# A change to a kernel

A Trainium2 kernel in raw Bass. Each change is traced through the code before it is run; then its result is given, and at the end why.

## The inputs

From the reference program:

~~~python
kernel_name = 'mk_adaln_d1_jaxref_r8_d39bb7'
~~~

The reference program's inputs, by name, type and shape:

~~~text
L0_attn_x: float32 [4, 1024, 128]
L0_attn_w_qkv: float32 [384, 128]
L0_attn_w_proj: float32 [128, 128]
L0_attn_b_proj: float32 [128]
L0_ffn_g1: float32 [128]
L0_ffn_g2: float32 [128]
L0_ffn_wq: float32 [128, 1024]
L0_ffn_wk: float32 [128, 256]
L0_ffn_wv: float32 [128, 256]
L0_ffn_wo: float32 [1024, 128]
L0_ffn_router_w: float32 [128, 8]
L0_ffn_router_b: float32 [8]
L0_ffn_w1: float32 [8, 128, 256]
L0_ffn_w2: float32 [8, 128, 256]
L0_ffn_w3: float32 [8, 256, 128]
L0_c: float32 [4, 128]
L0_wmod: float32 [128, 768]
~~~

## The kernel

This version passes the check below. Parts that the changes do not touch are left out, as marked.

~~~python
from contextlib import ExitStack
import numpy as np
import concourse.bass as bass
from concourse import mybir
F32 = mybir.dt.float32
F16 = mybir.dt.float16
BF16 = mybir.dt.bfloat16
I32 = mybir.dt.int32
U32 = mybir.dt.uint32
ALU = mybir.AluOpType
ACT = mybir.ActivationFunctionType
AX = mybir.AxisListType
P = 128
B, S, D = 4, 1024, 128
NT = S // P
HKV, G, HD = 4, 4, 64
E, HID = 8, 256
TOPK = 2
CAP = B * S // 8
NTOK = B * S
NTT = NTOK // P
WQK = 2 * 2 * P + 2 * HD + HD
W_K = 4 * P
W_V = W_K + 2 * HD
SLOTS = 8
ETILES = 40
ROUNDS = ETILES // SLOTS
WE = 2 * HID + 2 * D
DW = D + 1
LN_EPS, RMS_EPS = 1e-5, 1e-6
A_SCALE = float(1.0 / np.sqrt(8.0).astype(np.float32))
NKV = B * HKV
OBANK = [range(0, 3), range(3, 6), range(6, 8)]
BLOCKS = [(j, i) for bank in OBANK for j in range(NT) for i in bank if i >= j]
SPH = len(BLOCKS) // 4
SPR = G * SPH
VW = 2 * HD + 2
def segments(c):
    out = []
    for at, (j, i) in enumerate(BLOCKS[4 * c:4 * c + 4]):
        if out and out[-1][0] == j and out[-1][1] + out[-1][2] == i:
            out[-1][2] += 1
        else:
            out.append([j, i, 1, at])
    return out
PIECES = [(i, h) for i in range(NT - 1, -1, -1) for h in range(i // 4 + 1)]
READER = {"max": "V", "row": "A", "k": "V", "v": "V", "q": "V", "r": "V", "turn": "A", "out": "V"}
def reader(entry):
    return READER[entry[0]]
PROJ = {6: ("k", 0), 7: ("k", 1), 8: ("q", 0, 0), 9: ("r", 0, 0), 10: ("q", 0, 1), 11: ("r", 0, 1), 12: ("v",),
        14: ("q", 1, 0), 15: ("r", 1, 0), 16: ("q", 1, 1), 17: ("r", 1, 1)}
OUTP = {18: ("turn", 0), 20: ("turn", 1), 22: ("turn", 2), 24: ("turn", 3), 25: ("out", 0), 34: ("out", 1)}
SUM_AT = {9: 0, 13: 1, 18: 2}
HIGH_AT = {11: 0, 15: 1, 20: 2}
LOW_AT = {12: 0, 17: 1, 21: 2}
def side_work(first, last):
    steps = []
    for s in range(SPR):
        h, c = divmod(s, SPH)
        now = []
        maxima = not (last and h == G - 1)
        if c < 6 and maxima:
            now += [("max", h, *PIECES[2 * c + n]) for n in range(2)]
        if not last and s in PROJ:
            now.append(PROJ[s])
        if not first and s in OUTP:
            now.append(OUTP[s])
        if c == 6 and maxima:
            now.append(("row", h))
        steps.append(now)
    return steps
PROLOGUE = [PROJ[s] for s in sorted(PROJ)] + [("max", G - 1, *p) for p in PIECES] + [("row", G - 1)]
EPILOGUE = [OUTP[s] for s in sorted(OUTP)]
def count(entries, eng=None):
    return sum(1 for e in entries if eng is None or reader(e) == eng)
HIGH_AFTER = {("r", 0, 0): 0, ("v",): 1, ("r", 1, 1): 2}
NORM_AFTER = {("k", 1): 2, ("r", 0, 0): 3, ("v",): 4, ("r", 1, 1): 5}
LOW_V = [s for s in range(SPR) if s % SPH in (1, 5, 7)]
def lows(it, s, eng):
    mine = [k for k in range(SPR) if (k in LOW_V) == (eng == "V")]
    return it * len(mine) + sum(1 for k in mine if k < s)
def flat(steps):
    return [e for st in steps for e in st]
def start(it, eng=None):
    if isinstance(it, int) and it == 0:
        return count(PROLOGUE, eng)
    if isinstance(it, int) and it == NKV:
        return start(NKV - 1, eng) + count(flat(side_work(False, True)), eng)
    return it * count(flat(side_work(False, False)), eng) + (count(PROLOGUE, eng) - count(EPILOGUE, eng))
SB = 3
assert all(count(w) % SB == 0 for w in (PROLOGUE, flat(side_work(True, False)), flat(side_work(False, False))))
class Steps:
    def __init__(self, widths):
        self.width = widths
        self.chunks = []
        self.first = []
        for s, w in enumerate(widths):
            self.first.append(len(self.chunks))
            for lo in range(0, w, 4):
                self.chunks.append((s, lo, min(4, w - lo)))
        self.first.append(len(self.chunks))
        self.n = len(widths)
        self.nchunks = len(self.chunks)
    def emptied(self, c, bank):
        return (c + 1 - bank) // 2
def build(nc, x, cT, wmod, w_qkvT, w_projT, b_proj, g1, g2, w_kv, w_o, router_w, router_b, w_exp, consts,
          cos_t, sin_t, out):
    ctx = ExitStack()
    with ctx:
        def sb(name, shape, dt=F32):
            return ctx.enter_context(nc.sbuf_tensor(name, shape, dt))
        def sem(name):
            return ctx.enter_context(nc.semaphore(name))
        rows_in = nc.dram_tensor("rows_in", [ETILES * P, DW], F32).ap()
        xnT_d = nc.dram_tensor("xnT_d", [B, P, 2, S], F16).ap()
        w_d = nc.dram_tensor("w_d", [HKV, P, 2, WQK], F16).ap()
        rows_out = nc.dram_tensor("rows_out", [NTOK + ETILES * P, D], F32).ap()
        psS = ctx.enter_context(nc.psum_tensor("psS", [P, 2, 1024], F32))
        psT = ctx.enter_context(nc.psum_tensor("psT", [P, 2, 512], F32))
        psO = ctx.enter_context(nc.psum_tensor("psO", [P, 2, 512], F32))
        score_banks = [psS[:, 0, 0:512], psS[:, 0, 512:1024]]
        out_banks = [psS[:, 1, 0:512], psS[:, 1, 512:1024], psO[:, 0, :]]
        side_banks = [psT[:, 0, :], psT[:, 1, :], psO[:, 1, :]]
        psTf = psT[:, :, :].rearrange("p a b -> p (a b)")
# ... lines 125 to 138 left out
        earlier = sb("earlier", [P, P], BF16)
# ... lines 140 to 153 left out
        def carve(words, restart=False):
            if restart:
                taken[0] = 0
            a = arena[:, taken[0]:taken[0] + words]
            taken[0] += words
            assert taken[0] <= 27 * S, taken[0]
            return a
        def tiles(a, n=D):
            return a.rearrange("p (j d) -> p j d", d=n)
# ... lines 163 to 177 left out
        def half16(words):
            return carve(words).bitcast(F16)
# ... lines 180 to 191 left out
        xs = half16(2 * S).rearrange("p (r a n) -> p r a n", r=2, a=2)
        att = carve(4 * S).rearrange("p (r j n) -> p r j n", r=2, j=NT)
        wexp_all = carve(SLOTS * WE, True).rearrange("p (k n) -> p k n", k=SLOTS)
        exp_xs = carve(SLOTS * DW)
# ... lines 196 to 201 left out
        NE = NTT * E
# ... lines 203 to 224 left out
        wo = sb("wo", [P, 2, 2 * D])
        vb = sb("vb", [P, 2, NT, VW], F16)
        pmax = sb("pmax", [P, 2, NT, 2])
        hmax = sb("hmax", [P, 2, NT])
        hrow = sb("hrow", [NT, 2, P], F16)
        oinv = sb("oinv", [P, NT])
        x1 = sb("x1", [P, B, NT, D])
        hres = sb("hres", [P, B, NT, D])
        wsplit = hres[:, :, :, :].rearrange("p b j d -> p (b j d)").bitcast(F16)[:, 0:2 * HKV * WQK].rearrange(
            "p (h a n) -> p h a n", h=HKV, a=2)
        expert = sb("expert", [P, B, NT])
        wy = sb("wy", [P, B, NT])
        wx = sb("wx", [P, B, NT])
        st4 = sb("st4", [P, B, 2, NT])
        rstd4 = sb("rstd4", [P, B, NT])
        sm1, sm2 = sb("sm1", [P, NTT]), sb("sm2", [P, NTT])
        row_sum16 = sb("row_sum16", [P, B * 16], BF16)
        carry = sb("carry", [P, B, 16])
        ohm16 = sb("ohm16", [P, NTT * E], BF16)
        ntile, tend, base = (sb(n, [P, E]) for n in ("ntile", "tend", "base"))
        past7, slotf = sb("past7", [P, ETILES]), sb("slotf", [P, NTT])
        back = sb("back", [P, SLOTS], U32)
        slot = sb("slot", [P, NTT], U32)
        texp = sb("texp", [1, ETILES], I32)
        late_in = sem("late_in")
        const_in, mod_e, mod_lhs, mod_mm, mod_cp, vec = (sem("const_in"), sem("mod_e"), sem("mod_lhs"),
                                                         sem("mod_mm"), sem("mod_cp"), sem("vec"))
        xnat_in, xrow_in = sem("xnat_in"), sem("xrow_in")
        n1_V, n1_P, n1_t, n1_T = sem("norm1_vec"), sem("norm1_pool"), sem("norm1_turned"), sem("norm1_T")
        n2_V, n2_P, n2_t, n2_T = sem("norm2_vec"), sem("norm2_pool"), sem("norm2_turned"), sem("norm2_T")
        a_qkv, a_qkv_cp = sem("a_qkv"), sem("a_qkv_cp")
        a_proj, a_proj_used = sem("a_proj"), sem("a_proj_used")
        wo_in, loads_in = [sem("wo_in0"), sem("wo_in1")], [sem("loads_in0"), sem("loads_in1")]
        xn_out, xn_hi, xn_lo = sem("xn_out"), sem("xn_high"), sem("xn_low")
        wraw_in, w_hi, w_lo, w_out = sem("wraw_in"), sem("w_high"), sem("w_low"), sem("w_out")
        waited = sem("waited")
        projected, wo_used = sem("projected"), sem("wo_used")
        side_full, side_V, side_A = sem("side_full"), sem("side_read_vec"), sem("side_read_act")
        r_sum, r_hi, r_lo, qk_in = sem("rotated"), sem("high_halves"), sem("low_halves"), sem("qk_in")
        max_ready, row_in = sem("max_ready"), sem("row_in")
        b_hi, lo_V, lo_P, b_read, v_hi = (sem("high_probs"), sem("low_probs_vec"), sem("low_probs_pool"),
                                          sem("outputs_read"), sem("high_values"))
        b_scores, b_exp, b_out, b_sum, b_norm, ones_set = (sem("b_scores"), sem("b_exp"), sem("b_out"), sem("b_sum"),
                                                           sem("b_norm"), sem("ones_set"))
        rt_var, rt_rstd, rt_ready, rt_t, rt_T, rt_mm, rt_d, rt_e, rt_sum, rt_cnt = (sem(n) for n in (
            "rt_var", "rt_rstd", "rt_ready", "rt_turned", "rt_T", "rt_logits", "rt_diff", "rt_exp", "rt_row_sums", "rt_counts"))
        vecc, veck, vecr = sem("vecc"), sem("veck"), sem("vecr")
        class Att:
            def __init__(self, n):
                self.S, self.M, self.E, self.T, self.TA, self.TV, self.PV = (sem(f"{n}_{w}") for w in (
                    "scores", "max", "exp", "turned", "turned_act", "turned_vec", "pv"))
        attA = Att("a")
        a_onorm, rsum_ready, plan, final = sem("a_onorm"), sem("rsum_ready"), sem("plan"), sem("final")
        e_z, e_oh, e_rank, e_slot = sem("e_z"), sem("e_one_hot"), sem("e_ranks"), sem("e_slot")
        scat = sem("scat")
        weighted, fin_P = sem("weighted"), sem("fin_pool")
        slot_in = [sem(f"slot_in{k}") for k in range(SLOTS)]
        m_xT, m_xTc, m_ab, m_a, m_u, m_h, m_y, m_yc = (sem(n) for n in (
            "m_xT", "m_xTc", "m_ab", "m_a", "m_u", "m_h", "m_y", "m_yc"))
        m_out = [sem(f"m_out{k}") for k in range(SLOTS)]
        gath = [sem(f"gathered{b}") for b in range(B)]
        fin, out_done, zero_in, fill_ready = sem("fin"), sem("out_done"), sem("zero_in"), sem("fill_ready")
        stepsA = Steps([NT] * NT)
        N1V, N1P, N2V, N2P = 6, 4, 9, 9
        NCONST, NLATE = 3, 9
        block = ctx.enter_context(nc.Block())
        def bc_mod(b, k):
            return mod[:, b, k * D:(k + 1) * D].unsqueeze(1).to_broadcast([P, NT, D])
        def bc_tok(stat):
            return stat.unsqueeze(2).to_broadcast([P, NT, D])
        def bc_row(v):
            return v.unsqueeze(1).to_broadcast([P, NT, D])
        def m_w(k):
            return wexp_all[:, k, :]
        def m_xs(k):
            return exp_xs[:, k * DW:k * DW + D]
        def psE(k):
            return psS[:, k // 2, (k % 2) * 512:(k % 2) * 512 + 512]
        @block.sync
        def _(sp):
            def load_nat(b):
                sp.dma_start(x_nat[:, :, :], x[b].rearrange("(j p) e -> p j e", p=P)).then_inc(xnat_in, 16)
            def load_row(b):
                sp.dma_start(x_row, x[b].rearrange("(p j) e -> p j e", p=P)).then_inc(xrow_in, 16)
# ... lines 309 to 322 left out
            def load_round(it, p):
                sp.dma_start(xs[:, p, :, :], xnT_d[it // HKV]).then_inc(loads_in[p], 16)
                sp.dma_start(wkv[:, p, :, :], w_d[it % HKV]).then_inc(loads_in[p], 16)
            def load_wo(it, p):
                sp.dma_start(wo[:, p, :], w_o[it % HKV]).then_inc(wo_in[p], 16)
            def spread_qk(n, p):
                def move(dst, src):
                    sp.dma_start(dst, src).then_inc(qk_in, 16)
# ... lines 331 to 340 left out
            def spread_q_low(n, p):
                sp.wait_ge(r_lo, 3 * n + 3)
                for h in range(2):
                    sp.dma_start(qA[0:HD, p, h::2, :], qlo[HD * h:HD * h + HD, :, :]).then_inc(qk_in, 16)
            def spread_row(read, p, g):
                sp.wait_ge(side_A, read)
                sp.dma_start(qB[HD:HD + 1, p, g, :].rearrange("o (i t) -> o i t", t=P),
                             hrow[:, g % 2, :]).then_inc(row_in, 16)
# ... lines 349 to 353 left out
            for b in range(B):
# ... lines 355 to 357 left out
                if b < B - 1:
                    sp.wait_ge(n2_P, N2P * b + 2)
                    load_row(b + 1)
                else:
                    sp.wait_ge(w_out, 16)
                    sp.wait_ge(xn_out, 16 * (B - 2))
# ... lines 364 to 375 left out
            def round_loads(it, p, first, last, ahead):
# ... lines 377 to 380 left out
                def row_of(h):
                    return start(it, "A") + work.index(("row", h)) + 1
                spread_row(row_of(0), p, 1)
                spread_row(row_of(1), p, 2)
                if not last:
                    spread_qk(it + 1, 1 - p)
                spread_row(row_of(2), p, 3)
                if not last:
                    spread_q_low(it + 1, 1 - p)
                    spread_row(row_of(3), 1 - p, 0)
                if not first and not last:
                    sp.wait_ge(wo_used, it)
                    load_wo(it + 1, 1 - p)
            round_loads(0, 0, True, False, True)
            with sp.Fori(1, NKV - 3, 2) as it:
                round_loads(it, 1, False, False, True)
                round_loads(it + 1, 0, False, False, True)
            round_loads(NKV - 3, 1, False, False, True)
            round_loads(NKV - 2, 0, False, False, False)
            round_loads(NKV - 1, 1, False, True, False)
            sp.wait_ge(e_slot, 1)
            sp.wait_ge(scat, 16 * NTT)
            def load_tile(k, u):
                e = sp.value_load(texp[0:1, bass.ds(u, 1)], min_val=0, max_val=E - 1)
                sp.dma_start(m_w(k), w_exp[bass.ds(e, 1)].rearrange("o p n -> (o p) n")).then_inc(slot_in[k], 16)
                sp.dma_start(exp_xs[:, k * DW:(k + 1) * DW], rows_in[bass.ds(u * P, P), :]).then_inc(slot_in[k], 16)
# ... lines 407 to 416 left out
            for b in range(B):
                if b < 2:
                    sp.wait_ge(fin_P, b + 1)
                else:
                    sp.wait_ge(fin, b - 1)
                sp.dma_start(out[b].rearrange("(p j) e -> p j e", p=P), yg[b]).then_inc(out_done, 16)
            sp.wait_ge(out_done, 16 * B)
        @block.gpsimd
        def _(pool):
# ... lines 426 to 433 left out
            def power(dst, st):
                return pool.tensor_tensor(dst[:, :], st[:, 3, :], mhalf, ALU.pow)
            def norm1(c, part):
                if part == 0:
                    pool.wait_ge(n1_V, N1V * c + 3)
                    pool.tensor_tensor(sq1, n1, n1, ALU.mult).then_inc(n1_P, 1)
                elif part == 1:
                    pool.wait_ge(n1_V, N1V * c + 5)
                    power(rstd1, st1).then_inc(n1_P, 1)
                else:
                    pool.wait_ge(n1_V, N1V * c + 6)
                    pool.tensor_tensor(n1, n1, bc_mod(c, 1), ALU.mult).then_inc(n1_P, 1)
                    pool.wait_ge(n1_P, N1P * c + 3)
                    pool.tensor_tensor(n1, n1, bc_mod(c, 0), ALU.add).then_inc(n1_P, 1)
            def norm2(c, part):
                xb, hb = x1[:, c, :, :], hres[:, c, :, :]
                if part == 0:
# ... lines 451 to 454 left out
                    pool.tensor_tensor(xb, xb, x_row, ALU.add).then_inc(n2_P, 1)
                elif part == 1:
                    pool.wait_ge(n2_V, N2V * c + 3)
                    pool.tensor_tensor(sq2, n2, n2, ALU.mult).then_inc(n2_P, 1)
                elif part == 2:
                    pool.wait_ge(n2_V, N2V * c + 5)
                    power(rstd2, st2).then_inc(n2_P, 1)
                elif part == 3:
                    pool.wait_ge(n2_V, N2V * c + 6)
                    pool.tensor_tensor(n2, n2, bc_mod(c, 4), ALU.mult).then_inc(n2_P, 1)
# ... lines 465 to 467 left out
                    pool.tensor_tensor(sq2, hb, hb, ALU.mult).then_inc(n2_P, 1)
                elif part == 4:
                    pool.wait_ge(n2_V, N2V * c + 8)
                    power(rstd2, st2).then_inc(n2_P, 1)
                else:
                    pool.wait_ge(n2_V, N2V * c + 9)
                    pool.tensor_tensor(n2, n2, bc_row(gb1[:, :]), ALU.mult).then_inc(n2_P, 1)
            def norms(b, first, last):
                for which, part in ((2, 0), (1, 0), (2, 1), (1, 1), (2, 2), (1, 2), (2, 3), (2, 4), (2, 5)):
                    if which == 1 and not last:
                        norm1(b + 1, part)
                    if which == 2 and not first:
                        norm2(b - 1, part)
                    if (which, part) == (1, 0) and b >= 2:
                        input2_low(b - 2)
            def input2_low(c):
                pool.wait_ge(xn_hi, c + 1)
                pool.tensor_tensor(xhl[:, 1, :], xn, xhl[:, 0, :], ALU.subtract).then_inc(xn_lo, 1)
# ... lines 486 to 497 left out
            def rotated(c, n, base, p):
                rows = HD if c == 0 else P
                t = (0, 1, 0)[c]
                last = max(VEC_AT[e] for e in PROJ_V if (e[0] == "k" if c == 0 else e[0] in "qr" and e[1] == c - 1))
                pool.wait_ge(side_V, base + last + 1)
                pool.tensor_tensor(rp1[0:rows, t, :], rp1[0:rows, t, :], rp2[0:rows, t, :], ALU.add).then_inc(r_sum, 1)
            def low_half(c, n, p):
                t = (0, 1, 0)[c]
                pool.wait_ge(r_hi, 3 * n + c + 1)
                if c == 0:
                    pool.tensor_tensor(kC[0:HD, p, :], rp1[0:HD, t, :], kB[0:HD, p, :], ALU.subtract).then_inc(r_lo, 1)
                else:
                    pool.tensor_tensor(qlo[:, c - 1, :], rp1[:, t, :], qhi[:, c - 1, :], ALU.subtract).then_inc(r_lo, 1)
            PROJ_V = [e for e in PROJ.values() if e[0] in "kqr"]
            VEC_AT = {e: i for i, e in enumerate(x for x in PROLOGUE if reader(x) == "V")}
# ... lines 513 to 529 left out
            def pool_round(it, p, first, last):
                VEC_AT.clear()
                VEC_AT.update({e: i for i, e in enumerate(x for x in flat(side_work(first, last)) if reader(x) == "V")})
                for s in range(SPR):
                    if s not in LOW_V:
                        pool.wait_ge(b_hi, it * SPR + s + 1)
                        pool.tensor_tensor(pl[:, s % 4, :], pf[:, s % 4, :], ph[:, s % 4, :], ALU.subtract).then_inc(lo_P, 1)
                    if not last:
                        if s in SUM_AT:
                            rotated(SUM_AT[s], it + 1, start(it, "V"), 1 - p)
                        if s in LOW_AT:
                            low_half(LOW_AT[s], it + 1, 1 - p)
            pool_round(0, 0, True, False)
            with pool.Fori(1, NKV - 1, 2) as it:
                pool_round(it, 1, False, False)
                pool_round(it + 1, 0, False, False)
            pool_round(NKV - 1, 1, False, True)
            pool.wait_ge(rt_var, 1)
            for b in range(B):
# ... lines 549 to 565 left out
        def _(act):
            def attend(s, a, it, scale):
                def turned(st_, c):
                    sx, lo, n = s.chunks[c]
                    act.wait_ge(a.T, it * s.nchunks + c + 1)
                    act.activation(probT[:, sx % 3, lo * P:(lo + n) * P], psT[:, 0, 0:n * P], ACT.Copy).then_inc(a.TA, 1)
                done = 0
                for k in range(s.n + 2):
                    if k < s.n:
                        act.wait_ge(a.M, it * s.n + k + 1)
                        w = s.width[k] * P
                        act.activation(prob[:, k % 3, 0:w], psS[:, k % 2, 0:w], ACT.Exp,
                                       bias=(nmax if scale == 1.0 else nmaxs)[:, k % 4:k % 4 + 1], scale=scale,
                                       accum_out=sums[:, k:k + 1]).then_inc(a.E, 1)
                    if k >= 2:
# ... lines 581 to 585 left out
            def qkv_in(b):
                act.wait_ge(n1_t, b + 1)
                act.activation(hT, psS[:, 0, :], ACT.Copy).then_inc(n1_T, 1)
                act.wait_ge(a_qkv, 3 * b + 1)
                act.activation(qT, psS[:, 1, :], ACT.Copy).then_inc(a_qkv_cp, 1)
                act.wait_ge(a_qkv, 3 * b + 2)
                act.activation(kT, psS[:, 0, :], ACT.Copy).then_inc(a_qkv_cp, 1)
                act.wait_ge(a_qkv, 3 * b + 3)
                act.activation(va.rearrange("p j d -> p (j d)"), psTf, ACT.Copy).then_inc(a_qkv_cp, 1)
            def input2(c, stored, bank=psO[:, :, :].rearrange("d a n -> d (a n)")):
                act.wait_ge(n2_t, c + 1)
                if stored:
                    act.wait_ge(xn_out, 16 * c)
                    act.wait_ge(xn_lo, c)
                act.activation(xn.rearrange("d (p j) -> d j p", j=NT),
                               bank.rearrange("d (j p) -> d j p", p=P),
                               ACT.Copy).then_inc(n2_T, 1)
                act.wait_ge(n2_T, c + 1)
                act.activation(xhl[:, 0, :], xn, ACT.Copy).then_inc(xn_hi, 1)
            act.wait_ge(wraw_in, 16)
            act.activation(wsplit[:, :, 0, :], wraw, ACT.Copy).then_inc(w_hi, 1)
            qkv_in(0)
            attend(stepsA, attA, 0, A_SCALE)
            qkv_in(1)
            for b in range(1, B - 1):
                attend(stepsA, attA, b, A_SCALE)
                qkv_in(b + 1)
                input2(b - 1, b > 1)
            attend(stepsA, attA, B - 1, A_SCALE)
            input2(B - 2, True)
            input2(B - 1, True, psS[:, 0, :])
            def read(e, bank, full, p):
                act.wait_ge(side_full, full)
                src = side_banks[bank]
                if e[0] == "turn":
                    c, h = divmod(e[1], 2)
                    ins = act.activation(aT[:, c, h * 512:(h + 1) * 512], src, ACT.Copy)
                else:
                    g = (e[1] + 1) % 2
                    ins = act.activation(hrow[:, g, :], src[0:NT, 0:P], ACT.Copy)
                ins.then_inc(side_A, 1)
            p0 = list(PROLOGUE)
            for i, e in enumerate(p0):
                if reader(e) == "A":
                    read(e, i % SB, i + 1, 0)
            def high_probs(it, s):
                act.wait_ge(b_exp, it * SPR + s + 1)
                act.activation(ph[:, s % 4, :], pf[:, s % 4, :], ACT.Copy).then_inc(b_hi, 1)
            def act_round(it, p, first, last):
                steps = side_work(first, last)
                i = 0
                for s in range(SPR):
                    act.wait_ge(b_scores, it * SPR + s + 1)
                    act.activation(pf[:, s % 4, :], score_banks[s % 2], ACT.Exp).then_inc(b_exp, 1)
                    if s > 0:
                        high_probs(it, s - 1)
                    elif not first:
                        high_probs(it - 1, SPR - 1)
                    for e in steps[s]:
                        if reader(e) == "A":
                            read(e, i % SB, start(it) + i + 1, 1 - p)
                        i += 1
            act.wait_ge(xn_out, 16 * B)
            act_round(0, 0, True, False)
            with act.Fori(1, NKV - 1, 2) as it:
                act_round(it, 1, False, False)
                act_round(it + 1, 0, False, False)
            act_round(NKV - 1, 1, False, True)
            high_probs(NKV - 1, SPR - 1)
            for i, e in enumerate(EPILOGUE):
                if reader(e) == "A":
                    read(e, i % SB, start(NKV) + i + 1, 0)
            for b in range(B):
                act.wait_ge(rt_t, b + 1)
                if b >= 2:
                    act.wait_ge(rt_mm, b - 1)
                act.activation(hfT[:, b % 2, :], psS[:, b % 2, :], ACT.Copy).then_inc(rt_T, 1)
            act.wait_ge(rt_d, 1)
            act.activation(sm2[:, :], sm1[:, :], ACT.Exp).then_inc(rt_e, 1)
            with act.Fori(0, ROUNDS) as rr:
                for k in range(SLOTS):
                    act.wait_ge(m_u, rr * SLOTS + k + 1)
                    act.activation(m_hv[:, k % 4, :], m_uv[:, k % 4, :], ACT.Gelu).then_inc(m_h, 1)
        @block.tensor
        def _(pe):
            def attend(s, a, it, scores, values):
                def turn(k):
                    pe.wait_ge(a.E, it * s.n + k + 1)
                    for c in range(s.first[k], s.first[k + 1]):
                        _, lo, n = s.chunks[c]
                        if c >= 2:
                            half = s.emptied(c, c % 2)
                            cnt = s.emptied(s.nchunks, c % 2)
                            pe.wait_ge((a.TA, a.TV)[c % 2], it * cnt + half)
                        for j in range(n):
                            last = pe.transpose(psT[:, c % 2, j * P:(j + 1) * P],
                                                prob[:, k % 3, (lo + j) * P:(lo + j + 1) * P], ident)
                        last.then_inc(a.T, 1)
                def pv(k):
                    cl = s.first[k + 1]
                    for q in range(2):
                        cnt = s.emptied(s.nchunks, q)
                        n = s.emptied(cl, q)
                        if n:
                            pe.wait_ge((a.TA, a.TV)[q], it * cnt + n)
                    values(k)
                for k in range(s.n + 3):
                    if k < s.n:
                        if k >= 2:
# ... lines 695 to 709 left out
            def qkv_of(b):
# ... lines 711 to 722 left out
                mm.then_inc(a_qkv, 1)
            def turn_input2(c, used, bank=None):
                pe.wait_ge(a_proj_used, used)
                pe.wait_ge(n2_P, N2P * (c + 1))
                for j in range(NT):
                    dst = psO[:, j // 4, (j % 4) * P:(j % 4 + 1) * P] if bank is None else bank[:, j * P:(j + 1) * P]
                    last = pe.transpose(dst, n2[:, j, :], ident)
                last.then_inc(n2_t, 1)
                pe.wait_ge(n2_T, c + 1)
            def attention(b):
                pe.wait_ge(a_qkv_cp, 3 * b + 3)
                def scoresA(i):
                    for h in range(2):
                        mm = pe.matmul(psS[:, i % 2, h * 512:(h + 1) * 512], qT[:, i * P:(i + 1) * P],
                                       kT[:, h * 512:(h + 1) * 512], start=True, stop=True)
                    return mm
                def projA(i):
                    pe.wait_ge(a_onorm, b * NT + i + 1)
                    pe.matmul(psO[:, i % 2, 256:256 + D], Oj[:, i % 2, :], wproj[:, :], start=True, stop=True).then_inc(a_proj, 1)
                def valuesA(i):
                    if i >= 2:
                        pe.wait_ge(a_proj_used, b * NT + i - 1)
                    for j in range(NT):
                        mm = pe.matmul(psO[:, i % 2, 0:D], probT[:, i % 3, j * P:(j + 1) * P], va[:, j, :],
                                       start=(j == 0), stop=(j == NT - 1))
                    mm.then_inc(attA.PV, 1)
                    if i >= 1:
                        projA(i - 1)
# ... lines 751 to 761 left out
            turn_input2(B - 2, NT * B)
            def fill(e, bank, p, n):
                dst = side_banks[bank]
                kind = e[0]
                if kind in "kqrv":
# ... lines 767 to 775 left out
                    h = e[-1]
                    w0 = W_K if kind == "k" else (2 * e[1] + (kind == "r")) * P
                    for k, (c, a) in enumerate(halves):
                        mm = pe.matmul(dst, wkv[:, p, c, w0:w0 + P], xs[:, p, a, h * 512:(h + 1) * 512],
                                       start=(k == 0), stop=(k == 2))
                    return mm
                if kind == "max":
                    g, i, h = (e[1] + 1) % G, e[2], e[3]
                    if g == 0 and (i, h) == PIECES[0]:
                        pe.wait_ge(qk_in, 144 * n + 144)
                    w = min(4, i + 1 - 4 * h) * P
                    diag = h == i // 4
                    mm = pe.matmul(dst[:, 0:w], qA[:, p, g, i * P:(i + 1) * P], kC[:, p, h * 512:h * 512 + w],
                                   start=True, stop=not diag)
                    if diag:
                        mm = pe.matmul(dst[:, w - P:w], identh[:, :], maskh[:, :], start=False, stop=True)
# ... lines 792 to 796 left out
                if kind == "turn":
                    c, h = divmod(e[1], 2)
                    for i in range(4):
                        mm = pe.transpose(dst[:, i * P:(i + 1) * P], att[:, p, 4 * h + i, c * P:(c + 1) * P], ident)
                    return mm
                for j in range(4):
# ... lines 803 to 807 left out
            def before(entries, i, base):
                if i < SB:
                    for eng, sm in (("V", side_V), ("A", side_A)):
                        if not (isinstance(base[eng], int) and base[eng] == 0):
                            pe.wait_ge(sm, base[eng])
                    return
                eng = reader(entries[i - SB])
                pe.wait_ge({"V": side_V, "A": side_A}[eng], base[eng] + count(entries[:i - SB + 1], eng))
            def side(entries, i, base, p, it):
                e = entries[i]
                before(entries, i, base)
                bank = i % SB
                nxt = e[0] in ("k", "q", "r", "v") or (e[0] in ("max", "row") and e[1] == G - 1)
                prev = e[0] in ("turn", "out")
                if prev:
# ... lines 823 to 825 left out
                    if e == ("out", 0):
                        k = entries.index(("turn", 3))
                        for eng, sm in (("V", side_V), ("A", side_A)):
                            pe.wait_ge(sm, base[eng] + count(entries[:k + 1], eng))
                mm = fill(e, bank, (1 - p) if (nxt or prev) else p, it + 1 if nxt else it)
                mm.then_inc(side_full, 1)
                if e == ("r", 1, 1):
# ... lines 833 to 837 left out
            def scoresB(it, p, s):
                g, c = divmod(s, SPH)
                if c == 0:
                    pe.wait_ge(row_in, 16 * (it * G + g) + 16)
# ... lines 842 to 850 left out
            def values_parts(it, p, s):
                g, c = divmod(s, SPH)
                def part(lo, hi):
                    for n in range(lo, hi):
# ... lines 855 to 859 left out
                        if first and not (isinstance(it, int) and it == 0 and g == 0):
                            pe.wait_ge(b_read, 3 * (it * G + g) - 2 + bank)
                        dst = out_banks[bank][:, (i % 3) * VW:(i % 3 + 1) * VW]
                        pe.matmul(dst, ph[:, s % 4, n * P:(n + 1) * P], vb[:, p, j, :],
# ... lines 864 to 866 left out
                        if last:
                            mm.then_inc(b_out, 1)
                def first_part():
                    eng = "V" if s in LOW_V else "P"
                    pe.wait_ge({"V": lo_V, "P": lo_P}[eng], lows(it, s, eng) + 1)
                    part(0, 2)
# ... lines 873 to 913 left out
            def turn_rows(b):
                pe.wait_ge(rt_ready, b + 1)
                if b >= 2:
                    pe.wait_ge(rt_T, b - 1)
                for j in range(NT):
                    last = pe.transpose(psS[:, b % 2, j * P:(j + 1) * P], hf[:, b, j, 0:D], ident)
                last.then_inc(rt_t, 1)
# ... lines 921 to 954 left out
            def second(t, k, reused):
                pe.wait_ge(m_h, t + 1)
                if reused:
                    pe.wait_ge(m_yc, t - 1)
                for c in range(2):
                    mm = pe.matmul(psO[:, k % 2, 0:P], m_hv[:, k % 4, c * P:(c + 1) * P],
                                   m_w(k)[:, 2 * HID + c * D:2 * HID + (c + 1) * D], start=(c == 0), stop=(c == 1))
                mm.then_inc(m_y, 1)
# ... lines 963 to 975 left out
        def _(v):
            class Chain:
                def __init__(self, s, start, per):
                    self.s, self.start, self.n, self.per = s, start, 0, per
                def __call__(self, ins):
                    self.n += 1
                    ins.then_inc(self.s, 1)
                    v.wait_ge(self.s, self.start + self.n)
                def end(self):
                    assert self.n == self.per, (self.n, self.per)
# ... lines 986 to 1003 left out
            def centred(n, per, c, src, dst, st, part):
                at = per * c
                if part == 0:
                    v.tensor_reduce(st[:, 0, :], src, AX.X, ALU.add).then_inc(n, 1)
                    v.wait_ge(n, at + 1)
                    v.tensor_scalar(st[:, 1, :], st[:, 0, :], -1.0 / D, None, ALU.mult).then_inc(n, 1)
                else:
                    v.wait_ge(n, at + 2)
                    v.tensor_tensor(dst, src, bc_tok(st[:, 1, :]), ALU.add).then_inc(n, 1)
            def variance(n, at, sq, st, eps):
                v.tensor_reduce(st[:, 2, :], sq, AX.X, ALU.add).then_inc(n, 1)
                v.wait_ge(n, at + 1)
                v.tensor_scalar(st[:, 3, :], st[:, 2, :], 1.0 / D, eps, ALU.mult, ALU.add).then_inc(n, 1)
            def norm1(c, part):
                if part < 2:
                    if part == 0:
                        v.wait_ge(xnat_in, 16 * c + 16)
                    centred(n1_V, N1V, c, x_nat, n1, st1, part)
                elif part == 2:
                    v.wait_ge(n1_P, N1P * c + 1)
                    variance(n1_V, N1V * c + 3, sq1, st1, LN_EPS)
                else:
                    v.wait_ge(n1_P, N1P * c + 2)
                    v.tensor_tensor(n1, n1, bc_tok(rstd1[:, :]), ALU.mult).then_inc(n1_V, 1)
            def norm2(c, part):
                if part < 2:
                    if part == 0:
                        v.wait_ge(n2_P, N2P * c + 2)
                    centred(n2_V, N2V, c, x1[:, c, :, :], n2, st2, part)
                elif part == 2:
                    v.wait_ge(n2_P, N2P * c + 3)
                    variance(n2_V, N2V * c + 3, sq2, st2, LN_EPS)
                elif part == 3:
                    v.wait_ge(n2_P, N2P * c + 4)
                    v.tensor_tensor(n2, n2, bc_tok(rstd2[:, :]), ALU.mult).then_inc(n2_V, 1)
                elif part == 4:
                    v.wait_ge(n2_P, N2P * c + 7)
                    variance(n2_V, N2V * c + 6, sq2, st2, RMS_EPS)
                else:
                    v.wait_ge(n2_P, N2P * c + 8)
                    v.tensor_tensor(n2, hres[:, c, :, :], bc_tok(rstd2[:, :]), ALU.mult).then_inc(n2_V, 1)
            NORM_AT = {0: (1, 0), 1: (1, 1), 2: (2, 0), 3: (2, 1), 4: (1, 2), 5: (2, 2), 6: (1, 3), 7: (2, 3)}
            def attention(b, first, last):
                def normA(k):
# ... lines 1048 to 1057 left out
                    which, part = NORM_AT.get(k, (0, 0))
                    if which == 1 and not last:
                        norm1(b + 1, part)
                    if which == 2 and not first:
                        norm2(b - 1, part)
                attend(stepsA, attA, b, A_SCALE, normA)
                normA(NT + 2)
                normA(NT + 3)
                if not first:
                    norm2(b - 1, 4)
                    norm2(b - 1, 5)
            NVEC = 11
# ... lines 1070 to 1116 left out
            v.wait_ge(ones_set, 4)
            def read(e, bank, full, p, it, own):
                v.wait_ge(side_full, full)
                src = side_banks[bank]
                kind = e[0]
                if kind == "k":
                    h = slice(e[1] * 512, (e[1] + 1) * 512)
                    v.tensor_tensor(rp1[0:HD, 0, h], src[0:HD, :], cosb[0:HD, 1, h], ALU.mult)
                    ins = v.tensor_tensor(rp2[0:HD, 0, h], src[HD:P, :], sinb[HD:P, 1, h], ALU.mult)
                elif kind == "v":
                    both = src.rearrange("p (j d) -> p j d", d=HD)
                    v.tensor_copy(vb[:, p, :, 0:HD], both).then_inc(v_hi, 1)
                    v.wait_ge(v_hi, it + 1)
                    ins = v.tensor_tensor(vb[:, p, :, HD + 2:VW], both, vb[:, p, :, 0:HD], ALU.subtract)
                elif kind in "qr":
                    h = slice(e[2] * 512, (e[2] + 1) * 512)
                    dst, tab = (rp1, cosb) if kind == "q" else (rp2, sinb)
                    if e == ("q", 1, 0):
                        v.wait_ge(r_lo, 3 * it + 1)
                    ins = v.tensor_tensor(dst[:, 1 - e[1], h], src, tab[:, 0, h], ALU.mult)
                elif kind == "max":
                    g, i, h = (e[1] + 1) % G, e[2], e[3]
                    w = min(4, i + 1 - 4 * h) * P
                    ins = v.tensor_reduce(pmax[:, g % 2, i, h:h + 1], src[:, 0:w], AX.X, ALU.max)
                else:
                    row = (it // HKV if not isinstance(it, int) else it // HKV)
                    dst = hres[:, row, 4 * e[1]:4 * e[1] + 4, :].rearrange("p j d -> p (j d)")
                    ins = v.tensor_tensor(dst, dst, src, ALU.add)
                ins.then_inc(side_V, 1)
                if kind == "max" and (e[2], e[3]) == PIECES[-1]:
                    g = (e[1] + 1) % G
                    v.wait_ge(side_V, own + 1)
                    v.tensor_reduce(hmax[:, g % 2, :], pmax[:, g % 2, :, :], AX.X, ALU.max, negate=True).then_inc(max_ready, 1)
            def norm(it, p, g, bank, part):
                n = 3 * (it * G + g) + bank
                m = len(OBANK[bank])
                at = slice(3 * bank, 3 * bank + m)
                o = out_banks[bank][:, 0:m * VW].rearrange("p (i d) -> p i d", d=VW)
                dst = att[:, p, at, g * HD:(g + 1) * HD]
                if part == 0:
                    v.wait_ge(b_out, n + 1)
                    v.reciprocal(oinv[:, at], o[:, :, HD]).then_inc(b_sum, 1)
                    v.tensor_copy(dst, o[:, :, HD + 2:VW]).then_inc(b_sum, 1)
                elif part == 1:
                    v.wait_ge(b_sum, 2 * n + 2)
                    v.tensor_tensor(dst, dst, o[:, :, 0:HD], ALU.add).then_inc(b_read, 1)
                else:
                    v.wait_ge(b_read, n + 1)
                    v.tensor_tensor(dst, dst, oinv[:, at].unsqueeze(2).to_broadcast([P, m, HD]), ALU.mult).then_inc(b_norm, 1)
            def low_probs(it, s):
                v.wait_ge(b_hi, it * SPR + s + 1)
                v.tensor_tensor(pl[:, s % 4, :], pf[:, s % 4, :], ph[:, s % 4, :], ALU.subtract).then_inc(lo_V, 1)
            def high_half(c, n, p):
                v.wait_ge(r_sum, 3 * n + c + 1)
                t = (0, 1, 0)[c]
                if c == 0:
                    v.tensor_copy(kB[0:HD, p, :], rp1[0:HD, t, :]).then_inc(r_hi, 1)
                else:
                    v.tensor_copy(qhi[:, c - 1, :], rp1[:, t, :]).then_inc(r_hi, 1)
            own = 0
            for i, e in enumerate(PROLOGUE):
                if reader(e) == "V":
                    read(e, i % SB, i + 1, 0, 0, own)
                    own += 1
                if e in HIGH_AFTER:
                    high_half(HIGH_AFTER[e], 0, 0)
                if e in NORM_AFTER:
                    norm2(B - 1, NORM_AFTER[e])
            def vec_round(it, p, first, last):
                steps = side_work(first, last)
                i, own = 0, 0
                for s in range(SPR):
                    h, c = divmod(s, SPH)
                    between = []
                    if s >= 1 and s - 1 in LOW_V:
                        between.append(lambda s=s: low_probs(it, s - 1))
                    if s == 0 and not first and SPR - 1 in LOW_V:
                        between.append(lambda: low_probs(it - 1, SPR - 1))
                    if c >= 6:
                        between.append(lambda h=h, c=c: norm(it, p, h, 0, c % 3))
                    elif h > 0:
                        between.append(lambda h=h, c=c: norm(it, p, h - 1, 1 + c // 3, c % 3))
                    elif not first:
                        between.append(lambda c=c: norm(it - 1, 1 - p, G - 1, 1 + c // 3, c % 3))
                    if s in HIGH_AT and not last:
                        between.append(lambda s=s: high_half(HIGH_AT[s], it + 1, 1 - p))
                    for e in steps[s]:
                        if reader(e) == "V":
                            n = it - 1 if e[0] == "out" else it + 1
                            read(e, i % SB, start(it) + i + 1, 1 - p, n, start(it, "V") + own)
                            own += 1
# ... lines 1208 to 1212 left out
            vec_round(0, 0, True, False)
            with v.Fori(1, NKV - 1, 2) as it:
                vec_round(it, 1, False, False)
                vec_round(it + 1, 0, False, False)
            vec_round(NKV - 1, 1, False, True)
            for bank in (1, 2):
                for part in range(3):
                    norm(NKV - 1, 1, G - 1, bank, part)
            own = 0
            for i, e in enumerate(EPILOGUE):
                if reader(e) == "V":
                    read(e, i % SB, start(NKV) + i + 1, 0, NKV - 1, start(NKV, "V") + own)
                    own += 1
            v.wait_ge(side_V, start(NKV, "V") + count(EPILOGUE, "V"))
            ch = Chain(vecc, 0, 73)
            for b in range(B):
# ... lines 1229 to 1260 left out
            for b in range(B):
                if b == 0:
                    ch(v.memset(carry[:, 0, :], 0.0))
                else:
                    ch(v.tensor_tensor(carry[:, b, :], carry[:, b - 1, :], psO[:, 1, (b - 1) * 16:b * 16], ALU.add))
            ch(v.tensor_tensor(start_c, carry[:, :, :], psO[:, 0, 0:B * 16].rearrange("p (b a) -> p b a", b=B), ALU.add))
            for j in range(NT):
                ch(v.tensor_tensor(cntb[:, :, j, :], start_c if j == 0 else cntb[:, :, j - 1, :], ohb[:, :, j, :], ALU.add))
            ch(v.tensor_tensor(cnt[:, :, 1, :], cnt[:, :, 1, :], cnt[:, :, 0, :], ALU.add))
            ch(v.scalar_tensor_tensor(em.rearrange("p n k e -> p (n k e)"), cnt.rearrange("p n k e -> p (n k e)"), float(CAP),
# ... lines 1271 to 1312 left out
            def rows(k, stored):
                v.tensor_copy(m_xTs[:, k % 4, :], psT[:, k % 2, 0:P]).then_inc(m_xTc, 1)
                k %= SLOTS
                if stored is not None:
                    v.wait_ge(m_out[k], 16 * stored)
                v.tensor_copy(back[:, k:k + 1], exp_xs[:, k * DW + D:(k + 1) * DW])
            def outputs(t, k):
                v.wait_ge(m_y, t + 1)
                v.tensor_copy(m_yv[:, k, :], psO[:, k % 2, 0:P]).then_inc(m_yc, 1)
            def step(rr, k, ahead, behind):
                t = rr * SLOTS + k
                v.wait_ge(m_ab, t + 1)
                v.tensor_copy(m_av[:, k % 4, :], psE(k % 4)[:, 0:HID]).then_inc(m_a, 1)
                if ahead:
                    v.wait_ge(m_xT, t + 3)
                    rows(k + 2, rr + (k + 2) // SLOTS if behind or k + 2 >= SLOTS else None)
                v.wait_ge(m_a, t + 1)
                v.tensor_tensor(m_uv[:, k % 4, :], psE(k % 4)[:, HID:2 * HID], m_av[:, k % 4, :], ALU.mult).then_inc(m_u, 1)
                if behind or k >= 3:
                    outputs(t - 3, (k - 3) % SLOTS)
# ... lines 1333 to 1344 left out
            for b in range(B):
# ... lines 1346 to 1349 left out
                if b < 2:
                    ins.then_inc(weighted, 1)
                else:
                    ch(ins)
                    v.tensor_tensor(yg[b], yg[b], hres[:, b, :, :], ALU.add).then_inc(fin, 1)
            ch.end()
def kernel(**inputs):
# ... lines 1357 to 1359 left out
    def row(a):
        return np.ascontiguousarray(a.reshape(-1))
    half = HD // 2
    turned = np.concatenate([np.arange(half, HD), np.arange(half)])
    def heads(w, hs, rot):
        cols = np.concatenate([h * HD + (turned if rot else np.arange(HD)) for h in hs])
        return w[:, cols]
# ... lines 1367 to 1380 left out
    cos, sin = (np.tile(f(ticks), (1, 4)).T for f in (np.cos, np.sin))
# ... lines 1382 to 1406 left out
    args = {k: nc.dram_tensor(k + "_dram", v.shape, mybir.dt.from_np(v.dtype), kind="ExternalInput").ap()
            for k, v in arrays.items()}
    out = nc.dram_tensor("out_dram", (B, S, D), F32, kind="ExternalOutput").ap()
# ... lines 1410 to 1413 left out
~~~

## The check

Each version is built for the chip and then run in the instruction-level simulator with its race detector on. The run must end, and the outputs must be finite and agree with the reference within bounds. A version can fail by a data race, a semaphore race, a deadlock, NaN or inf, wrong values, a read of memory that it has not written, or a refusal by the build. The simulator fills memory that was never written with NaN and refuses most reads of bytes that still belong to an earlier tile.

## Change 1, to the kernel above

~~~diff
--- before.py
+++ after.py
@@ -51,8 +51,8 @@
         14: ("q", 1, 0), 15: ("r", 1, 0), 16: ("q", 1, 1), 17: ("r", 1, 1)}
 OUTP = {18: ("turn", 0), 20: ("turn", 1), 22: ("turn", 2), 24: ("turn", 3), 25: ("out", 0), 34: ("out", 1)}
 SUM_AT = {9: 0, 13: 1, 18: 2}
-HIGH_AT = {11: 0, 15: 1, 20: 2}
-LOW_AT = {12: 0, 17: 1, 21: 2}
+HIGH_AT = {11: 0, 15: 1, 21: 2}
+LOW_AT = {12: 0, 17: 1, 22: 2}
 def side_work(first, last):
     steps = []
     for s in range(SPR):
@@ -262,6 +262,7 @@
         side_full, side_V, side_A = sem("side_full"), sem("side_read_vec"), sem("side_read_act")
         r_sum, r_hi, r_lo, qk_in = sem("rotated"), sem("high_halves"), sem("low_halves"), sem("qk_in")
         max_ready, row_in = sem("max_ready"), sem("row_in")
+        b_low = sem("low_values_out")
         b_hi, lo_V, lo_P, b_read, v_hi = (sem("high_probs"), sem("low_probs_vec"), sem("low_probs_pool"),
                                           sem("outputs_read"), sem("high_values"))
         b_scores, b_exp, b_out, b_sum, b_norm, ones_set = (sem("b_scores"), sem("b_exp"), sem("b_out"), sem("b_sum"),
@@ -631,6 +632,12 @@
             def high_probs(it, s):
                 act.wait_ge(b_exp, it * SPR + s + 1)
                 act.activation(ph[:, s % 4, :], pf[:, s % 4, :], ACT.Copy).then_inc(b_hi, 1)
+            def low_outputs(it, p, g, bank):
+                m = len(OBANK[bank])
+                act.wait_ge(b_out, 3 * (it * G + g) + bank + 1)
+                o = out_banks[bank][:, 0:m * VW].rearrange("p (i d) -> p i d", d=VW)
+                act.activation(att[:, p, 3 * bank:3 * bank + m, g * HD:(g + 1) * HD], o[:, :, HD + 2:VW],
+                               ACT.Copy).then_inc(b_low, 1)
             def act_round(it, p, first, last):
                 steps = side_work(first, last)
                 i = 0
@@ -645,6 +652,13 @@
                         if reader(e) == "A":
                             read(e, i % SB, start(it) + i + 1, 1 - p)
                         i += 1
+                    h, c = divmod(s, SPH)
+                    if c == 6:
+                        low_outputs(it, p, h, 0)
+                    elif c in (0, 3) and h > 0:
+                        low_outputs(it, p, h - 1, 1 + c // 3)
+                    elif c in (0, 3) and not first:
+                        low_outputs(it - 1, 1 - p, G - 1, 1 + c // 3)
             act.wait_ge(xn_out, 16 * B)
             act_round(0, 0, True, False)
             with act.Fori(1, NKV - 1, 2) as it:
@@ -652,6 +666,8 @@
                 act_round(it + 1, 0, False, False)
             act_round(NKV - 1, 1, False, True)
             high_probs(NKV - 1, SPR - 1)
+            for bank in (1, 2):
+                low_outputs(NKV - 1, 1, G - 1, bank)
             for i, e in enumerate(EPILOGUE):
                 if reader(e) == "A":
                     read(e, i % SB, start(NKV) + i + 1, 0)
@@ -1153,14 +1169,12 @@
                 at = slice(3 * bank, 3 * bank + m)
                 o = out_banks[bank][:, 0:m * VW].rearrange("p (i d) -> p i d", d=VW)
                 dst = att[:, p, at, g * HD:(g + 1) * HD]
-                if part == 0:
-                    v.wait_ge(b_out, n + 1)
+                if part == 1:
+                    v.wait_ge(b_low, n + 1)
                     v.reciprocal(oinv[:, at], o[:, :, HD]).then_inc(b_sum, 1)
-                    v.tensor_copy(dst, o[:, :, HD + 2:VW]).then_inc(b_sum, 1)
-                elif part == 1:
-                    v.wait_ge(b_sum, 2 * n + 2)
                     v.tensor_tensor(dst, dst, o[:, :, 0:HD], ALU.add).then_inc(b_read, 1)
-                else:
+                elif part == 2:
+                    v.wait_ge(b_sum, n + 1)
                     v.wait_ge(b_read, n + 1)
                     v.tensor_tensor(dst, dst, oinv[:, at].unsqueeze(2).to_broadcast([P, m, HD]), ALU.mult).then_inc(b_norm, 1)
             def low_probs(it, s):
~~~

### Trace

1. The diff in order.
 - `HIGH_AT`/`LOW_AT`: entry 2 moves from steps 20/21 to 21/22. It touches `rp1`, `qhi`, `qlo`, `r_hi`, `r_lo`.
 - New semaphore `b_low`.
 - ScalarE gains `low_outputs(it, p, g, bank)`: it waits `b_out`, reads columns HD+2..VW of `out_banks[bank]`, writes `att`, and increments `b_low`.
 - `act_round` calls it at c = 6 (bank 0), and at c = 0 and 3 (banks 1 and 2 of the previous head). Two more calls follow the last round.
 - VectorE `norm`: part 0 becomes empty. Part 1 waits `b_low`, does the reciprocal (`b_sum`) and the add (`b_read`). Part 2 waits `b_sum` at n+1 and `b_read` at n+1.

2. Block counts. Bank 0 has 3+2+1 = 6 blocks, bank 1 has 12+2+1 = 15, bank 2 has 14+1 = 15. The total is 36, so SPH = 9 and SPR = 36. Bank 0 ends at block 5 (step 1), bank 1 at block 20 (step 5), bank 2 at block 35 (step 8). LOW_V is c in 1, 5, 7.

3. Does `b_low` count in the order that `norm` assumes? In round 0, h=0 skips c=0 and c=3 because `first` is true. The c=6 call is n=0. For h=1, c=0 gives n=1, c=3 gives n=2, c=6 gives n=3. In round 1, c=0 is `low_outputs(0, 0, 3, 1)`: n = 3*3+1 = 10, after bank 0 of head 3 gave n=9. The last round ends at n=45, and the two trailing calls give 46 and 47. Each wait `b_low >= n+1` therefore names exactly one increment. `1 + c // 3` is 1 at c=0 and 2 at c=3. The slot argument `1 - p` matches `norm(it - 1, 1 - p, ...)`.

4. `b_sum` now gets one increment per n instead of two, and the wait changed from `2 * n + 2` to `n + 1`. For n=0 the reciprocal gives 1 and the wait is 1; for n=47 both are 48. The printed increments and waits agree.

5. Can VectorE read before the data is there? Part 1 waits `b_low >= n+1`, raised on completion of the ScalarE copy, which waited `b_out >= n+1`. The removed direct `b_out` wait is thus carried through ScalarE. The add reads `dst` written by that copy. Part 2 reads `dst` (covered by `b_read`) and `oinv` (covered by `b_sum`). The Trainium skill's VectorE page warns that its drain does not make a same-engine read-after-write safe; both producers here have waits.

6. Could PE overwrite the bank under the reciprocal? Formerly the add waited for it through `b_sum`; now it follows directly. PE waits `b_read >= 3 * (it * G + g) - 2 + bank`; for head 1, bank 0 that is 1, the add of n=0. The reciprocal stands before this add on VectorE, and the Trainium skill's PSUM page calls that queue strict FIFO. Both read the same bank with the same start partition, the reciprocal first and shorter (m elements against m*64). Its read is behind the add's completion. The add writes `att`, not `oinv`, so the two have no dependence. Closed by the FIFO order and the increment on the later instruction.

7. Is there a PSUM bank conflict? ScalarE reads `out_banks[bank]` between `b_out` and `b_low`; VectorE touches it only after `b_low`; PE writes it only after `b_read`. The side bank `psO[:, 1, :]` and score banks are other 2 KiB banks. ScalarE reading PSUM and writing SBUF in fp32, with m*VW at most 390 of 512 words, is legal.

8. Who else touches `att` slot p when ScalarE writes it? PE transposes of the data from two rounds back run in the previous round as the "turn" entries, steps 18 to 24. `READER` gives "turn" to ScalarE, so ScalarE itself waited `side_full` past every one before its next write there. VectorE's part 2 on that slot two rounds back precedes VectorE's later `lo_V` increments, which PE awaits before `b_out`. Both orders hold.

9. First write of `att`, in arena bytes: ScalarE reaches it at round 0 step 6, after `xn_out >= 16 * B` and `b_out >= 1`. That `b_out` needs probability steps 0 and 1, so PE has waited `lo_P` for step 0 and `lo_V` for step 1. VectorE and Pool have then passed their prologue work, including everything VectorE awaited. The aliasing lines are left out, but VectorE's former first write at step 6 had no printed order that this chain lacks. Later reuse of these bytes, by `lg` and others, is by VectorE after its own norms and hence behind `b_low`.

10. Can ScalarE now block the pipeline? At step s, c=0 wants values of s-4 (previous step 5), c=3 also s-4 (previous step 8), c=6 wants s-5. ScalarE has already issued exp(s), high(s-1) and its side reads of s. Values s-4 need low(s-4), made by VectorE at its step s-3 or Pool at s-4, both fed by `b_hi` already issued. VectorE part 1 stands at c = 1, 4, 7, one step after each ScalarE copy. PE's first bank 1 block of a head is index 6 (step 1), and waits for VectorE c=1, which waits for ScalarE c=0, which waits for values from four steps earlier. Bank 2's first block is index 21 (step 5), against VectorE c=4. No loop appears. The order in `pe_round` is left out, but four slots of `pf` and `ph` already tie score step s to the use of s-4.

11. The tail: ScalarE does `high_probs(NKV-1, 35)` before the two waits on `b_out`. Step 35 has c=8, so its low half is Pool's. VectorE's trailing norms follow `b_low` 47 and 48. The epilogue turns come after on ScalarE, so nothing circles.

12. Does the move to 21/22 break `rp1`, `qhi` or a DMA? Pool's sum at 18 raises `r_sum`; VectorE copies at 21; Pool waits `r_hi` at 22. Order 0, 1, 2 is preserved. `spread_q_low` stands after `row_of(2)`, read at step 24, so it already starts later. `qk_in` is first needed at step 27 by the head-3 maximum. `spread_qk` may wait to 21, while the row for head 2 went out before it. Next round's k writes `rp1` at step 6, after PE waited `qk_in >= 144 * n + 144`, which includes DMAs behind `r_lo`. It closes.

13. Resources: one more semaphore on roughly 118 stays below the 256 on the core, of which some are reserved. There is no new SBUF, and Copy and Exp already alternate on ScalarE here.

14. Weighing: no fault was followed to a failure. The riskiest new access is ScalarE's write to `att`, closed by its own `side_full` waits for the turns and by `b_out`. The next is the reciprocal left unwaited before the add, closed by VectorE's FIFO with `b_read`. What remains is in left-out lines of `pe_round` and `side`. The forecast is a pass.

Verdict before the run: it passes the check (chance of passing: 88 in 100).

### Result

The version passed the check.

## Why change 1 passed

A near version failed with a data race:

~~~text
PsumBankConflict: PSUM bank conflict (core 0): DVE READ(psS) and the earlier Activation READ(psS) both use PSUM bank 2, partitions 0-31, and nothing orders them: the earlier instruction is Activation instruction #106 and engine DVE is only synchronized with Activation instructions through #104.
Prior Instruction I-1627 : ACT Activation wait:S[b_out]>=1 out=[dt.float32@arena_set+23552:[[27648, 128], [256, 3], [1, 64]]] in=[dt.float32@psS_set+1090:[[2048, 128], [130, 3], [1, 64]], 0, 1, 0] func=ActivationFunctionType.Copy  update:S[low_values_out]++1
[cut]
~~~

From that version to this one:

~~~diff
--- before.py
+++ after.py
@@ -1170,11 +1170,9 @@
                 o = out_banks[bank][:, 0:m * VW].rearrange("p (i d) -> p i d", d=VW)
                 dst = att[:, p, at, g * HD:(g + 1) * HD]
-                if part == 0:
-                    v.wait_ge(b_out, n + 1)
+                if part == 1:
+                    v.wait_ge(b_low, n + 1)
                     v.reciprocal(oinv[:, at], o[:, :, HD]).then_inc(b_sum, 1)
-                elif part == 1:
-                    v.wait_ge(b_low, n + 1)
                     v.tensor_tensor(dst, dst, o[:, :, 0:HD], ALU.add).then_inc(b_read, 1)
-                else:
+                elif part == 2:
                     v.wait_ge(b_sum, n + 1)
                     v.wait_ge(b_read, n + 1)
~~~

The change moves the copy of `o[:, :, HD + 2:VW]` to ScalarE while VectorE still reads the same bank for the reciprocal and the add. That shared bank is where it could most easily have broken. In this version part 1 opens with `v.wait_ge(b_low, n + 1)`, so both VectorE reads come after ScalarE's copy. That copy waited `b_out` for n+1, so PE's data is also in place.

The near version ran `v.reciprocal(oinv[:, at], o[:, :, HD])` in part 0 behind `b_out` alone, the semaphore ScalarE's copy also waits on. Its message names ScalarE's read at `psS_set+1090`. That is 1024 + 66, the low columns of `out_banks[0]`, in PSUM bank 2, against an unordered DVE read of that bank. The DVE instruction is not printed; it is likely this reciprocal.

The reciprocal reads column 64 of each group and the copy columns 66 to 129, so only the bank is shared. The deciding rule, in the message and in the Trainium skill's PSUM page, is that two engines may not be in one bank and quadrant at once, reads included. The skill reports read-against-read collisions measured on trn2; this kernel on a chip is not run.

PE's next write waits `b_read`, raised by the add that follows the reciprocal in VectorE's FIFO.

The trace in hindsight. Step 7 decided it, with steps 5 and 6 carrying the order.

False counts, with NKV = B * HKV = 16:
- Step 3, "The last round ends at n=45": it is 3*(15*4+3) = 189, and the trailing calls are n=190 and 191, not "46 and 47".
- Step 4's equality at "n=47" is true, but 47 comes from step 3's false last n; the last is n=191, where increments and wait are both 192.
- Step 11, "`b_low` 47 and 48": the trailing norms wait for 191 and 192.

The one-to-one match of increments and waits survives.

Steps 9, 10 and 12 lean partly on left-out lines: the arena aliasing, `pe_round` and `spread_qk`. The pass settles those doubts for the simulator only.

To carry over. When one of several readers of a PSUM bank moves to another engine, check that it and every reader of that bank left on a different engine are ordered, as by a wait for the other's completion, even where the columns differ. A shared wait on the producer does not order the readers.
